# Sharing the query/key row scaling of the projection phase between VectorE and ScalarE

A Trainium2 kernel in raw Bass, reviewed for correctness before it was run.

## The reference

~~~python
import numpy as np
import jax
import jax.numpy as jnp
def _softmax(x, axis=-1):
    return jax.nn.softmax(x, axis=axis)
def _gelu(x):
    return jax.nn.gelu(x, approximate=True)
def _silu(x):
    return jax.nn.silu(x)
def _sigmoid(x):
    return jax.nn.sigmoid(x)
def _layernorm(x, axis=-1, eps=1e-05):
    m = jnp.mean(x, axis=axis, keepdims=True)
    v = jnp.var(x, axis=axis, keepdims=True)
    return (x - m) / jnp.sqrt(v + eps)
def _scatter_add(tgt, idx, src, axis=0):
    return tgt.at[idx].add(src)
def _segment_sum(src, seg, n):
    return jax.ops.segment_sum(src, seg, n)
kernel_name = 'mk_adj_ffn_d1_adj_r2_ccd89c'
def setup_inputs(seed: int=0):
    np.random.seed(seed)
    _w = jnp.asarray
    def _rec_inputs():
        import jax
        import jax.numpy as jnp
        _gk = jax.random.key(seed)
        x = -0.0005207 + 1.001 * jax.random.normal(jax.random.fold_in(_gk, 1), (3327, 128), jnp.float32)
        _a = jax.random.bernoulli(jax.random.fold_in(_gk, 2), 0.00120228, (3327, 3327))
        adj = _a.astype(jnp.int32)
        return (x, adj)
    x, adj = _rec_inputs()
    def _L0_gnn_setup():
        import jax, jax.numpy as jnp
        import numpy as np
        N, D, H = (4096, 128, 128)
        KEEP_RATIO = 0.5
        TEMP = 1.0
        COS_EPS = 0.0001
        NEG = -9000000000000000.0
        def _cos_normalize(x):
            n = jnp.linalg.norm(x, axis=-1, keepdims=True)
            return x / jnp.maximum(n, COS_EPS)
        key = jax.random.key(seed)
        k1, k2, k3, k4 = jax.random.split(key, 4)
        features = jax.random.normal(k1, (N, D), dtype=jnp.float32)
        adj = jax.random.randint(k2, (N, N), 0, 2, dtype=jnp.int32)
        Wq = jax.random.normal(k3, (H, D), dtype=jnp.float32) * 0.001
        Wk = jax.random.normal(k4, (H, D), dtype=jnp.float32) * 0.001
        return {'features': features, 'adj': adj, 'Wq': Wq, 'Wk': Wk}
    _L0_gnn_all = _L0_gnn_setup()
    _L0_gnn_in = {k: v for k, v in _L0_gnn_all.items() if k in ('Wq', 'Wk')}
    del _L0_gnn_all
    def _L0_ffn_setup():
        import jax, jax.numpy as jnp
        import numpy as np
        D_MODEL = 128
        N_EXPERTS = 16
        HIDDEN = 256
        SCALE = 0.02
        key = jax.random.key(seed)
        ks = jax.random.split(key, 5)
        x = jax.random.normal(ks[0], (4, 4096, D_MODEL), dtype=jnp.float32)
        gate_w = jax.random.normal(ks[1], (D_MODEL, N_EXPERTS), dtype=jnp.float32) * SCALE
        gate_b = jnp.zeros((N_EXPERTS,), dtype=jnp.float32)
        w1 = jax.random.normal(ks[2], (N_EXPERTS, D_MODEL, HIDDEN), dtype=jnp.float32) * SCALE
        w2 = jax.random.normal(ks[3], (N_EXPERTS, D_MODEL, HIDDEN), dtype=jnp.float32) * SCALE
        w3 = jax.random.normal(ks[4], (N_EXPERTS, HIDDEN, D_MODEL), dtype=jnp.float32) * SCALE
        return {'x': x, 'gate_w': gate_w, 'gate_b': gate_b, 'w1': w1, 'w2': w2, 'w3': w3}
    _L0_ffn_all = _L0_ffn_setup()
    _L0_ffn_in = {k: v for k, v in _L0_ffn_all.items() if k in ('gate_w', 'gate_b', 'w1', 'w2', 'w3')}
    del _L0_ffn_all
    return {'x': x, 'adj': adj, 'L0_gnn_Wq': _L0_gnn_in['Wq'], 'L0_gnn_Wk': _L0_gnn_in['Wk'], 'L0_ffn_gate_w': _L0_ffn_in['gate_w'], 'L0_ffn_gate_b': _L0_ffn_in['gate_b'], 'L0_ffn_w1': _L0_ffn_in['w1'], 'L0_ffn_w2': _L0_ffn_in['w2'], 'L0_ffn_w3': _L0_ffn_in['w3']}
def reference(x, adj, L0_gnn_Wq, L0_gnn_Wk, L0_ffn_gate_w, L0_ffn_gate_b, L0_ffn_w1, L0_ffn_w2, L0_ffn_w3):
    import jax
    import jax.numpy as jnp
    def _L0_gnn_ref(features, adj, Wq, Wk):
        import jax, jax.numpy as jnp
        import numpy as np
        N, D, H = (4096, 128, 128)
        KEEP_RATIO = 0.5
        TEMP = 1.0
        COS_EPS = 0.0001
        NEG = -9000000000000000.0
        def _cos_normalize(x):
            n = jnp.linalg.norm(x, axis=-1, keepdims=True)
            return x / jnp.maximum(n, COS_EPS)
        Qn = _cos_normalize(features @ Wq.T)
        Kn = _cos_normalize(features @ Wk.T)
        raw_att = Kn @ Qn.T
        att = jnp.where(adj > 0, raw_att, NEG) * TEMP
        att = jax.nn.softmax(att, axis=1)
        prop_fea = att @ features
        adj_mask = (jnp.sum(adj, axis=1) > 0).astype(features.dtype)[:, None]
        prop_fea = adj_mask * prop_fea + (1.0 - adj_mask) * features
        return (1.0 - KEEP_RATIO) * prop_fea + KEEP_RATIO * features
    def _L0_ffn_ref(x, gate_w, gate_b, w1, w2, w3):
        import jax, jax.numpy as jnp
        import numpy as np
        D_MODEL = 128
        N_EXPERTS = 16
        HIDDEN = 256
        SCALE = 0.02
        n_experts = w1.shape[0]
        logits = jnp.einsum('bsd,de->bse', x, gate_w) + gate_b
        probs = jax.nn.softmax(logits, axis=-1)
        top_probs, top_idx = jax.lax.top_k(probs, 2)
        top_probs = top_probs / jnp.sum(top_probs, axis=-1, keepdims=True)
        dispatch = jnp.sum(jax.nn.one_hot(top_idx, n_experts, dtype=x.dtype) * top_probs[..., None], axis=-2)
        h1 = jnp.einsum('bsd,edh->bseh', x, w1)
        h2 = jnp.einsum('bsd,edh->bseh', x, w2)
        hidden = jax.nn.silu(h1) * h2
        expert_out = jnp.einsum('bseh,eho->bseo', hidden, w3)
        return jnp.einsum('bseo,bse->bso', expert_out, dispatch)
    x = x + _L0_gnn_ref(_layernorm(x, axis=-1), adj, L0_gnn_Wq, L0_gnn_Wk)
    x = x + _L0_ffn_ref(_layernorm(x, axis=-1)[None], L0_ffn_gate_w, L0_ffn_gate_b, L0_ffn_w1, L0_ffn_w2, L0_ffn_w3)[0]
    return x
_drawn_inputs = setup_inputs
def setup_inputs(seed=0):
    import zlib
    import numpy as np
    out = dict(_drawn_inputs(seed))
    spreads = {'L0_ffn_gate_b': (0.0, 0.8)}
    factors = {'L0_gnn_Wq': 4.798,
     'L0_gnn_Wk': 4.757,
     'L0_ffn_gate_w': 8.0,
     'L0_ffn_w1': 8.0,
     'L0_ffn_w2': 8.0,
     'L0_ffn_w3': 8.0}
    for name, (base, spread) in spreads.items():
        noise = np.random.default_rng([zlib.crc32(name.encode()), seed]).standard_normal(out[name].shape)
        drawn = base * np.exp(spread * noise) if base else spread * noise
        out[name] = jnp.asarray(drawn.astype(out[name].dtype))
    for name, factor in factors.items():
        out[name] = (out[name] * factor).astype(out[name].dtype)
    return out
~~~

## The kernel before

This version passed the check below.

Parts that the change does not touch are left out, as marked.

~~~python
from contextlib import ExitStack
import concourse.bass as bass
from concourse import mybir
F32 = mybir.dt.float32
F16 = mybir.dt.float16
I32 = mybir.dt.int32
U32 = mybir.dt.uint32
ALU = mybir.AluOpType
ACT = mybir.ActivationFunctionType
AX_X = mybir.AxisListType.X
P = 128
LN_EPS = 1e-5
COS_EPS = 1e-4
MASKED = -30000.0
NO_ROW = 1 << 20
def spread(eng, body, count, unroll, lead, trail, done=0):
    turns = (count - trail - lead) // unroll
    for i in range(done, lead):
        body(i, i % unroll)
    if turns > 0:
        with eng.Fori(0, turns) as turn:
            for k in range(unroll):
# ... lines 23 to 25 left out
def at_least(i, n):
    return not isinstance(i, int) or i >= n
def before(i, n):
    return not isinstance(i, int) or i < n
def graph_attention_moe(nc, x, adj, Wq, Wk, gate_w, gate_b, w1, w2, w3, out):
    N, D = x.shape
    E, _, H = w1.shape
    T = -(-N // P)
    NP = T * P
    G = T // 2
    CH = 2 * P
    LAST = N - (T - 1) * P
    LAST16 = LAST // 16 * 16
    assert D == P and Wq.shape[0] == P and T % 2 == 0 and H == 2 * P and 0 < LAST < P and LAST > LAST16
    ROW = D + 2
    REGION = NP + P
    SLOTS = (2 * NP + E * (P - 1)) // P
    EARLY = ((G - 2) * 2 * CH - E * (P - 1)) // P
    EARLY -= (EARLY - SLOTS) % 8
    BLOCK = P // (P // E)
    PARTS = [0, 4, 14, T]
    BY_VECTOR = [(0, 10), (14, 20)]
    AW = 2 * D + 2
    SEGS = [0, 4, 7, 10, G]
    AHEAD, BEHIND = SEGS[1], 3
    BUF = [u % 3 for u in range(G - 1)] + [3]
    assert G % 3 == 1 and REGION % BLOCK == 0 and SLOTS <= P and BLOCK == 16
    with ExitStack() as ctx:
        def sb(name, shape, dt):
            return ctx.enter_context(nc.sbuf_tensor(name, shape, dt))
        def sem(name):
            return ctx.enter_context(nc.semaphore(name))
        routed = nc.dram_tensor("routed_rows", [(E + 1) * REGION, ROW], F32).ap()
        expert_out = nc.dram_tensor("expert_rows", [2 * NP, D], F32).ap()
# ... lines 60 to 97 left out
        sq_sb = p_full[:, 1, :]
        qn_sb = p_full[:, 2:4, :]
        ss = sb("ss", [P, 2, 4], F32)
        ss_max = sb("ss_max", [P, 2, 4], F32)
        rnorm = sb("rnorm", [P, 2, 4], F32)
        o_sb = sb("o_sb", [P, 2, 2 * D + 1], F32)
        mix = sb("mix", [P, 2, D], F32)
# ... lines 105 to 108 left out
        f2 = sb("f2", [P, 2, D], F32)
        f2_t = sb("f2_t", [P, CH], F32)
        logits = sb("logits", [P, 2, E], F32)
        top_v = sb("top_v", [P, 2, 8], F32)
# ... lines 113 to 151 left out
        mask_flat = mask[:, :, :].rearrange("p a n -> p (a n)")
        xt_sb = mask_flat[:, 0:4 * CH].rearrange("p (b n) -> p b n", b=4)
        ht_hi = mask_flat[:, 1024:1024 + 4 * H].rearrange("p (b n) -> p b n", b=4)
        ht_lo = mask_flat[:, 2048:2048 + 4 * H].rearrange("p (b n) -> p b n", b=4)
        ya_sb = qk_hi[:, :, :, :].rearrange("p g a n -> p (g a n)").bitcast(F32)
        yb_sb = qk_lo[:, :, :, :].rearrange("p g a n -> p (g a n)").bitcast(F32)
        bank = [ctx.enter_context(nc.psum_tensor(f"bank{i}", [P, 512], F32)) for i in range(4)]
        o_ps = ctx.enter_context(nc.psum_tensor("o_ps", [P, 2, 512], F32))
        misc = [ctx.enter_context(nc.psum_tensor(f"misc{i}", [P, 512], F32)) for i in range(2)]
        xt_bank = [misc[0][:, b * P:(b + 1) * P] for b in range(4)]
        f2t_bank = misc[1][:, 0:CH]
        slots_bank = [misc[0][0:1, 0:2 * P], misc[1][0:1, 0:2 * P]]
        logits_bank, rank_bank = misc[1][:, CH:CH + 2 * E], misc[1][:, CH + P // 2:CH + P // 2 + 3 * E]
        y_bank = [o_ps[:, b % 2, b // 2 * D:(b // 2 + 1) * D] for b in range(4)]
        x_in = [sem(f"x_in{i}") for i in range(len(PARTS) - 1)]
        w_in, gate_in = sem("w_in"), sem("gate_in")
        adj_in = [sem(f"adj_in{s}") for s in range(len(SEGS) - 1)]
        w_raw_in, w_hi_done, w_lo_done = sem("w_raw_in"), sem("w_hi_done"), sem("w_lo_done")
        waited = sem("waited")
        x_padded, adj_padded, const_steps, consts = sem("x_padded"), sem("adj_padded"), sem("const_steps"), sem("consts")
        stats_done, aggr_done, var_done, rstd_done = sem("stats_done"), sem("aggr_done"), sem("var_done"), sem("rstd_done")
        id_ready, shift_done = sem("id_ready"), sem("shift_done")
        f_done, f_done2 = sem("f_done"), sem("f_done2")
        f_hi_done, f_lo_done = sem("f_hi_done"), sem("f_lo_done")
        wt_ps, wt_done = sem("wt_ps"), sem("wt_done")
        ft_ps, ft_copied, proj_ps, squared = sem("ft_ps"), sem("ft_copied"), sem("proj_ps"), sem("squared")
        ss_summed, ss_clamped, rnorm_done = sem("ss_summed"), sem("ss_clamped"), sem("rnorm_done")
        qn_scaled, qt_ps, q_hi_done, q_lo_done = sem("qn_scaled"), sem("qt_ps"), sem("q_hi_done"), sem("q_lo_done")
        mask0_done = sem("mask0_done")
        mask_done, s_done, p_done, p_hi_done = sem("mask_done"), sem("s_done"), sem("p_done"), sem("p_hi_done")
        p_lo_done, pv_done, o_evac = sem("p_lo_done"), sem("pv_done"), sem("o_evac")
        pool_ep, dve_ep = sem("pool_ep"), sem("dve_ep")
        weights_ready, x2_ready, var2_ready, rstd2_ready = sem("weights_ready"), sem("x2_ready"), sem("var2_ready"), sem("rstd2_ready")
        f2_ready, gap_ready, one_hot_ready = sem("f2_ready"), sem("gap_ready"), sem("one_hot_ready")
        tails_ready, places_ready, place_steps = sem("tails_ready"), sem("places_ready"), sem("place_steps")
        rows_free, rows_hi_ready, rows_lo_ready = sem("rows_free"), sem("rows_hi_ready"), sem("rows_lo_ready")
        f2t_ps, f2t_done, logits_ps, gate_exp, rank_ps = sem("f2t_ps"), sem("f2t_done"), sem("logits_ps"), sem("gate_exp"), sem("rank_ps")
        rows_stored, pad_stored = sem("rows_stored"), sem("pad_stored")
        sched_steps, slots_ready, slots_ps, sched_done, pads_ready = sem("sched_steps"), sem("slots_ready"), sem("slots_ps"), sem("sched_done"), sem("pads_ready")
        x_rows_in = [sem(f"x_rows_in{b}") for b in range(8)]
        tail_done = sem("tail_done")
        xt_ps, xt_done, h_ps, act_done, hid_done = sem("xt_ps"), sem("xt_done"), sem("h_ps"), sem("act_done"), sem("hid_done")
        ht_ps, ht_hi_done, ht_lo_done, y_ps, y_done = sem("ht_ps"), sem("ht_hi_done"), sem("ht_lo_done"), sem("y_ps"), sem("y_done")
        y_stored = [sem(f"y_stored{b}") for b in range(8)]
        ya_in = [sem(f"ya_in{i}") for i in range(5)]
        yb_in = [sem(f"yb_in{i}") for i in range(5)]
        CUTS = [0, 5, 10, 15, 20, T]
        sum_a, sum_done, out_stored = sem("sum_a"), sem("sum_done"), sem("out_stored")
        POOL_EP = 4
        DVE_EP = 18
        PLACE_STEPS = 4
        def proj_bank(g):
            return bank[(g - G) % 4]
        def normed(n):
# ... lines 206 to 218 left out
        def _(sp):
# ... lines 220 to 229 left out
            sp.dma_start(gate_sb[:, :], gate_w[:, :]).then_inc(gate_in, 16)
            sp.dma_start(gate_bias[:, :], gate_b.rearrange("(a e) -> a e", a=1).to_broadcast([P, E])).then_inc(gate_in, 16)
            def load_adj(c, last=False):
                for s in range(len(SEGS) - 1):
                    a, b = SEGS[s] * CH, min(SEGS[s + 1] * CH, N)
                    if isinstance(c, int) and c == 1:
                        sp.wait_ge(mask0_done, SEGS[s + 1])
                    elif at_least(c, 2):
                        wait_alone(sp, mask_done, (c - 2) * G + SEGS[s + 1])
                    if last:
                        r = c * CH
                        sp.dma_start(adj_sb[:, 0, a:b], adj[r:r + P, a:b]).then_inc(adj_in[s], 16)
                        sp.dma_start(adj_sb[0:LAST16, 1, a:b], adj[r + P:r + P + LAST16, a:b]).then_inc(adj_in[s], 16)
                        sp.dma_start(adj_sb[LAST16:LAST, 1, a:b], adj[r + P + LAST16:N, a:b]).then_inc(adj_in[s], 16)
                    else:
                        sp.dma_start(adj_sb[:, :, a:b],
                                     adj[bass.ds(c * CH, CH), a:b].rearrange("(i p) n -> p i n", p=P)).then_inc(adj_in[s], 16)
            sp.wait_ge(adj_padded, 1)
            load_adj(0)
# ... lines 249 to 287 left out
        def mix_output(c, ns, ep):
            xc = x_sb[:, bass.ds(c * CH, CH)].rearrange("p (a d) -> p a d", a=2)
            fc = f_sb[:, bass.ds(c * CH, CH)].rearrange("p (a d) -> p a d", a=2)
            wide = [P, 2, D]
            ep(ns.tensor_tensor(mix[:, :, :], mix[:, :, :], small[:, 3, :].unsqueeze(2).to_broadcast(wide), ALU.mult))
            ep(ns.tensor_tensor(keep[:, :, :], fc, small[:, 4, :].unsqueeze(2).to_broadcast(wide), ALU.mult))
            ep(ns.tensor_tensor(mix[:, :, :], mix[:, :, :], keep[:, :, :], ALU.add))
            ns.tensor_tensor(xc, xc, mix[:, :, :], ALU.add).then_inc(x2_ready, 1)
# ... lines 296 to 300 left out
        rows_lo = rows[:, :, D // 2:D].bitcast(F16).rearrange("p (a k) d -> p a k d", a=2)
        f2_twice = f2[:, :, :].unsqueeze(2).to_broadcast([P, 2, 2, D])
        @block.gpsimd
        def _(pool):
# ... lines 305 to 316 left out
            step(nc.gpsimd.memset(ones16[:, :], 1.0))
            step(nc.gpsimd.affine_select(out=before16[:, :], in_=ones16[:, :], compare_op=ALU.is_gt, fill=0.0,
                                         base=0, pattern=[[1, P]], channel_multiplier=-1))
            pool.wait_ge(id_ready, 1)
            step(nc.gpsimd.tensor_copy(id16[:, :], id32[:, :]))
            step(nc.gpsimd.iota(expert_i[:, :], pattern=[[1, E]], base=0, channel_multiplier=0))
            step(nc.gpsimd.tensor_copy(expert_f[:, :], expert_i[:, :]))
            step(nc.gpsimd.tensor_scalar(start_f[:, :], expert_f[:, :], float(REGION), 0.0, ALU.mult, ALU.add))
            step(nc.gpsimd.tensor_copy(next_row[:, :], start_f[:, :]))
            step(nc.gpsimd.tensor_copy(base_f[:, :], start_f[:, :]))
            step(nc.gpsimd.memset(euler[:, :], 2.718281828459045))
            step(nc.gpsimd.iota(dest_i[:, :, :], pattern=[[P, 2], [NP, 2]], base=0, channel_multiplier=1))
            nc.gpsimd.tensor_copy(dest_f[:, :, :], dest_i[:, :, :]).then_inc(consts, 1)
            def rstd_part(i):
                pool.wait_ge(var_done, i + 1)
                at = slice(PARTS[i], PARTS[i + 1])
                nc.gpsimd.tensor_tensor(rstd[:, at], var_eps[:, at], neg_half[:, at], ALU.pow).then_inc(rstd_done, 1)
                if i > 0:
                    pool.wait_ge(rstd_done, i + 1)
                    nc.gpsimd.tensor_tensor(shift[:, at], neg_mean[:, at], rstd[:, at], ALU.mult).then_inc(shift_done, 1)
            def norms(g, b):
                pool.wait_ge(ss_clamped, g + 1)
                if at_least(g, 2):
                    pool.wait_ge(qn_scaled, g - 1)
                nc.gpsimd.tensor_tensor(rnorm[:, b, :], ss_max[:, b, :], neg_half[:, 0:4], ALU.pow).then_inc(rnorm_done, 1)
            for i in range(len(PARTS) - 1):
                rstd_part(i)
            spread(pool, norms, G, 2, 2, 1)
            def f_low(g):
                pool.wait_ge(f_hi_done, next(i for i in range(1, len(PARTS)) if 2 * g + 2 <= PARTS[i]))
                two = f_aug[:, 2 * g:2 * g + 2, :]
                nc.gpsimd.tensor_tensor(two[:, :, D + 1:2 * D + 1], f_sb[:, g * CH:(g + 1) * CH].rearrange("p (a d) -> p a d", a=2),
                                        two[:, :, 0:D], ALU.subtract).then_inc(f_lo_done, 1)
            for g in range(G):
                f_low(g)
            step(nc.gpsimd.memset(pad_rows[:, :, :], 0.0))
            step(nc.gpsimd.memset(pad_rows[:, :, D + 1:D + 2].bitcast(I32), NO_ROW))
            step(nc.gpsimd.memset(tri_e[:, :, :], 1.0))
            step(nc.gpsimd.affine_select(out=tri_e[:, :, :], in_=tri_e[:, :, :], compare_op=ALU.is_ge, fill=0.0,
                                         base=0, pattern=[[1, E], [-1, E]], channel_multiplier=0))
            step(nc.gpsimd.iota(part_i[:, 0:1], pattern=[[0, 1]], base=0, channel_multiplier=1))
            step(nc.gpsimd.tensor_copy(part_f[:, :], part_i[:, 0:1]))
            per = P // E
            step(nc.gpsimd.memset(pad_e[:, :], 1.0))
            step(nc.gpsimd.affine_select(out=pad_e[:, :], in_=pad_e[:, :], compare_op=ALU.is_ge, fill=0.0,
                                         base=0, pattern=[[-per, E]], channel_multiplier=1))
            step(nc.gpsimd.affine_select(out=pad_e[:, :], in_=pad_e[:, :], compare_op=ALU.is_ge, fill=0.0,
                                         base=per - 1, pattern=[[per, E]], channel_multiplier=-1))
            step(nc.gpsimd.tensor_tensor(pad_pick[:, 0, :], pad_e[:, :], expert_f[:, :], ALU.mult))
            nc.gpsimd.tensor_scalar(pad_pick[:, 1, :], pad_pick[:, 0, :], float(-per), 0.0, ALU.mult, ALU.add).then_inc(consts, 1)
            pool.dma_start(routed[E * REGION:E * REGION + P, :], pad_rows[:, 0, :]).then_inc(pad_stored, 16)
            def attention_output(c):
# ... lines 369 to 451 left out
        def _(pe):
# ... lines 453 to 458 left out
            def project(i, b):
                o = 1 - b
                if i < G:
                    by_vector, by_scalar = normed(2 * i + 2)
                    if any(a <= 2 * i < b for a, b in BY_VECTOR):
                        pe.wait_ge(f_done, by_vector)
                    else:
                        pe.wait_ge(f_done2, by_scalar)
                    if i >= 2:
                        pe.wait_ge(ft_copied, i - 1)
                    for k in range(2):
                        last = nc.tensor.transpose(misc[b][:, k * P:(k + 1) * P],
                                                   f_sb[:, (2 * i + k) * D:(2 * i + k + 1) * D], id32[:, :])
                    last.then_inc(ft_ps, 1)
                if 1 <= i < G + 1:
                    g = i - 1
                    pe.wait_ge(ft_copied, g + 1)
                    for k in range(2):
                        last = nc.tensor.matmul(proj_bank(g)[:, k * CH:(k + 1) * CH], ft_sb[:, o, k * P:(k + 1) * P],
                                                wqk_t[:, :], start=True, stop=True)
                    last.then_inc(proj_ps, 1)
                if i >= 3:
                    g = i - 3
                    pe.wait_ge(qn_scaled, g + 1)
                    if g >= 2:
                        pe.wait_ge(q_lo_done, g - 1)
                    for a in range(2):
                        for k in range(2):
                            last = nc.tensor.transpose(o_ps[:, o, (2 * k + a) * P:(2 * k + a + 1) * P],
                                                       qn_sb[:, o, (2 * a + k) * P:(2 * a + k + 1) * P], id32[:, :])
                    last.then_inc(qt_ps, 1)
            def scores(c, u):
                if isinstance(c, int) and c == 0:
                    pe.wait_ge(q_lo_done, u + 1)
                    pe.wait_ge(mask0_done, u + 1)
                else:
                    pe.wait_ge(mask_done, (c - 1) * G + u + 1)
                s = bank[BUF[u]]
                k_hi = qk_hi[:, bass.ds(c, 1), 1, :]
                k_lo = qk_lo[:, bass.ds(c, 1), 1, :]
                for j in range(2):
                    to = s[:, j * CH:(j + 1) * CH]
                    q_hi = qk_hi[:, u, 0, j * P:(j + 1) * P]
                    q_lo = qk_lo[:, u, 0, j * P:(j + 1) * P]
                    nc.tensor.matmul(to, q_hi, k_hi, start=True, stop=False)
                    nc.tensor.matmul(to, q_hi, k_lo, start=False, stop=False)
                    nc.tensor.matmul(to, q_lo, k_hi, start=False, stop=False)
                    for a in range(2):
                        key = (2 * u + j) * P
                        last = nc.tensor.matmul(s[:, j * CH + a * P:j * CH + (a + 1) * P], mask[:, a, key:key + P],
                                                id16[:, :], start=False, stop=(a == 1))
                last.then_inc(s_done, 1)
# ... lines 511 to 518 left out
            def values(c, u):
# ... lines 520 to 527 left out
                for a in range(2):
                    for j in range(2):
                        at = slice(j * CH + a * P, j * CH + (a + 1) * P)
                        first, final = u == 0 and j == 0, u == G - 1 and j == 1
                        f = f_aug[:, 2 * u + j, :]
# ... lines 533 to 591 left out
            def expert_in(i, k8, expert):
                rows_first = isinstance(i, int) and i < EARLY
                if at_least(i, 1) and before(i, SLOTS + 1):
                    pe.wait_ge(xt_done, i)
                if rows_first and at_least(i, 1):
                    transpose_rows(i, k8)
                if at_least(i, 1) and before(i, SLOTS + 1):
                    b4, b2 = (k8 - 1) % 4, (k8 - 1) % 2
                    nc.tensor.matmul(bank[b2][:, :], xt_sb[:, b4, 0:P], w12_hi[:, bass.ds(expert, 1), :], start=True, stop=False)
                    nc.tensor.matmul(bank[b2][:, :], xt_sb[:, b4, P:2 * P], w12_hi[:, bass.ds(expert, 1), :], start=False, stop=False)
                    nc.tensor.matmul(bank[b2][:, :], xt_sb[:, b4, 0:P], w12_lo[:, bass.ds(expert, 1), :], start=False, stop=True).then_inc(h_ps, 1)
                if not rows_first and before(i, SLOTS):
                    transpose_rows(i, k8)
            def expert_out(i, k8, expert):
                if at_least(i, 2) and before(i, SLOTS + 2):
                    t, b4, b2 = i - 2, (k8 - 2) % 4, k8 % 2
                    pe.wait_ge(hid_done, t + 1)
# ... lines 609 to 654 left out
                expert_in(i + 1, (i + 1) % 8, expert_of.get(i))
        @block.scalar
        def _(act):
            act.wait_ge(wt_ps, 1)
            nc.scalar.copy(wqk_t[:, :], misc[0][:, 0:CH]).then_inc(wt_done, 1)
            def f_high(i):
                at = slice(PARTS[i], PARTS[i + 1])
                by_vector, by_scalar = normed(PARTS[i + 1])
                act.wait_ge(f_done, by_vector)
                if by_scalar:
                    act.wait_ge(f_done2, by_scalar)
                nc.scalar.copy(f_aug[:, at, 0:D], f_sb[:, at.start * D:at.stop * D].rearrange("p (t d) -> p t d", d=D)).then_inc(f_hi_done, 1)
            def project(i, k4):
                b, o = k4 % 2, 1 - k4 % 2
                if before(i, G):
                    act.wait_ge(ft_ps, i + 1)
                    if at_least(i, 2):
                        act.wait_ge(proj_ps, i - 1)
                    nc.scalar.copy(ft_sb[:, b, :], misc[b][:, 0:CH]).then_inc(ft_copied, 1)
                if at_least(i, 1) and before(i, G + 1):
                    act.wait_ge(proj_ps, i)
                    if at_least(i, 2):
                        act.wait_ge(ss_summed, i - 1)
                    nc.scalar.activation(sq_sb, proj_bank(k4 - 1)[:, :], ACT.Square).then_inc(squared, 1)
                if at_least(i, 3):
                    act.wait_ge(qt_ps, i - 2)
                    nc.scalar.copy(qk_hi[:, bass.ds(i - 3, 1), :, :],
                                   o_ps[:, o, :].rearrange("p (o a n) -> p o a n", o=1, a=2)).then_inc(q_hi_done, 1)
            def normalise(first, last):
                act.wait_ge(shift_done, 1 if last <= PARTS[2] else 2)
                for t in range(first, last):
                    nc.scalar.activation(f_sb[:, t * D:(t + 1) * D], x_sb[:, t * D:(t + 1) * D], ACT.Identity,
                                         scale=rstd[:, t:t + 1], bias=shift[:, t:t + 1]).then_inc(f_done2, 1)
            project(0, 0)
            project(1, 1)
            normalise(10, 14)
            project(2, 2)
            normalise(20, 23)
            project(3, 3)
            normalise(23, T)
            f_high(0)
            with act.Fori(1, G // 4) as turn:
                for k in range(4):
                    project(turn * 4 + k, k)
            f_high(1)
            for i in range(G // 4 * 4, G + 2):
                project(i, i % 4)
            def probabilities(c, u):
                act.wait_ge(s_done, c * G + u + 1)
                if u < 3 and at_least(c, 1):
                    act.wait_ge(pv_done, c * G + u - 3)
                elif 3 <= u < G - 1:
                    act.wait_ge(pv_done, c * G + u - 2)
                elif u == G - 1 and at_least(c, 1):
                    act.wait_ge(pv_done, c * G)
                b = BUF[u]
                nc.scalar.activation(p_full[:, b, :], bank[b][:, :], ACT.Exp).then_inc(p_done, 1)
                nc.scalar.activation(p_hi[:, b, :], bank[b][:, :], ACT.Exp).then_inc(p_hi_done, 1)
            def evacuate(c):
                act.wait_ge(pv_done, (c + 1) * G)
                nc.scalar.copy(o_sb[:, :, :], o_ps[:, :, 0:2 * D + 1]).then_inc(o_evac, 1)
            def copy_f2t(c):
                act.wait_ge(f2t_ps, c + 1)
                nc.scalar.copy(f2_t[:, :], f2t_bank).then_inc(f2t_done, 1)
            def exp_gate(c):
                act.wait_ge(gap_ready, c + 1)
                nc.scalar.activation(small[:, 8, :], small[:, 7, :], ACT.Exp).then_inc(gate_exp, 1)
            def rows_high(c):
                act.wait_ge(f2_ready, c + 1)
                act.wait_ge(rows_free, c + 1)
                nc.scalar.copy(rows_hi, f2_twice).then_inc(rows_hi_ready, 1)
            def weight_high(c, kind, e):
                act.wait_ge(w_raw_in, 16 * (c + 1))
                nc.scalar.copy(weight_parts(kind, e)[0], w_raw[:, :, :]).then_inc(w_hi_done, 1)
            def chunk(c, kind, e):
# ... lines 730 to 748 left out
            chunk(0, None, None)
            with act.Fori(0, E // 4) as lot:
                for kind in range(3):
                    chunk(lot * 3 + (kind + 1), kind, lot * 4)
            nc.scalar.activation(small[:, 11, :], neg_half[:, 0:2], ACT.Silu)
            evacuate(G - 1)
            def expert(i, k8):
                if before(i, SLOTS):
                    act.wait_ge(x_rows_in[k8], 2 * (i - k8) + 16)
                    if at_least(i, 8):
                        act.wait_ge(y_stored[k8], 2 * (i - k8))
                    nc.scalar.copy(y_idx[:, k8:k8 + 1], x_rows[:, k8, D + 1:D + 2].bitcast(I32))
                    nc.scalar.copy(y_gate[:, k8:k8 + 1], x_rows[:, k8, D:D + 1]).then_inc(tail_done, 1)
                    act.wait_ge(h_ps, i + 1)
                    nc.scalar.activation(act_sb[:, k8 % 4, :], bank[k8 % 2][:, 0:H], ACT.Silu).then_inc(act_done, 1)
                if at_least(i, 1) and before(i, SLOTS + 1):
                    act.wait_ge(ht_ps, i)
                    nc.scalar.copy(ht_hi[:, (k8 - 1) % 4, :], bank[2 + (k8 - 1) % 2][:, 0:H]).then_inc(ht_hi_done, 1)
                if at_least(i, 2):
                    t, b = i - 2, (k8 - 2) % 4
                    act.wait_ge(y_ps, t + 1)
                    nc.scalar.mul(y_sb[:, (k8 - 2) % 8, :], y_bank[b], y_gate[:, (k8 - 2) % 8:(k8 - 2) % 8 + 1]).then_inc(y_done, 1)
            for i in range(EARLY):
# ... lines 772 to 774 left out
                if i == 7:
                    rows_high(G - 1)
            spread(act, expert, SLOTS + 2, 8, EARLY, 2, done=EARLY)
            for b in range(8):
                act.wait_ge(y_stored[b], 16 * len(range(b, SLOTS, 8)))
            for i in reversed(range(5)):
                a, b = CUTS[i], CUTS[i + 1]
                act.dma_start(yb_sb[:, a * D:b * D].rearrange("p (t d) -> p t d", d=D),
                              expert_out[NP + a * P:NP + b * P, :].rearrange("(t p) d -> p t d", p=P)).then_inc(yb_in[i], 16)
        @block.vector
        def _(dve):
            def statistics(i):
# ... lines 787 to 793 left out
                at = slice(PARTS[i], PARTS[i + 1])
                nc.vector.tensor_scalar(neg_mean[:, at], mean_var[:, at, 0], -1.0, None, ALU.mult)
                nc.vector.tensor_scalar(var_eps[:, at], mean_var[:, at, 1], LN_EPS, None, ALU.add).then_inc(var_done, 1)
            def normalise(first, last):
                dve.wait_ge(rstd_done, next(i for i in range(1, len(PARTS)) if last <= PARTS[i]))
                for t in range(first, last):
                    nc.vector.tensor_scalar(f_sb[:, t * D:(t + 1) * D], x_sb[:, t * D:(t + 1) * D], mean_var[:, t, 0:1],
                                            rstd[:, t:t + 1], ALU.subtract, ALU.mult).then_inc(f_done, 1)
            def q_low(g, b):
                dve.wait_ge(q_hi_done, g + 1)
                nc.vector.tensor_tensor(qk_lo[:, bass.ds(g, 1), :, :], o_ps[:, b, :].rearrange("p (o a n) -> p o a n", o=1, a=2),
                                        qk_hi[:, bass.ds(g, 1), :, :], ALU.subtract).then_inc(q_lo_done, 1)
            def project(i, k4):
                b, o = k4 % 2, 1 - k4 % 2
                if before(i, G):
                    dve.wait_ge(squared, i + 1)
                    if at_least(i, 2):
                        dve.wait_ge(ss_clamped, i - 1)
                    nc.vector.tensor_reduce(ss[:, b, :], sq_sb.rearrange("p (a n) -> p a n", a=4),
                                            axis=AX_X, op=ALU.add).then_inc(ss_summed, 1)
                    dve.wait_ge(ss_summed, i + 1)
                    if at_least(i, 2):
                        dve.wait_ge(rnorm_done, i - 1)
                    nc.vector.tensor_scalar(ss_max[:, b, :], ss[:, b, :], COS_EPS * COS_EPS, None, ALU.max).then_inc(ss_clamped, 1)
                if at_least(i, 1) and before(i, G + 1):
                    dve.wait_ge(rnorm_done, i)
                    if at_least(i, 3):
                        dve.wait_ge(qt_ps, i - 2)
                    nc.vector.tensor_tensor(qn_sb[:, o, :].rearrange("p (a n) -> p a n", a=4),
                                            proj_bank(k4 - 1)[:, :].rearrange("p (a n) -> p a n", a=4),
                                            rnorm[:, o, :].unsqueeze(2).to_broadcast([P, 4, P]), ALU.mult).then_inc(qn_scaled, 1)
                if at_least(i, 2):
                    q_low(i - 2, b)
            def make_mask(c, u):
                s = next(s for s in range(len(SEGS) - 1) if u < SEGS[s + 1])
                if u == SEGS[s]:
                    if isinstance(c, int) and c == G - 1:
                        dve.wait_ge(adj_in[s], 16 * (c + 3))
                    else:
                        dve.wait_ge(adj_in[s], 16 * (c + 1))
                if at_least(c, 1):
                    dve.wait_ge(s_done, (c - 1) * G + u + 1)
                at = slice(u * CH, (u + 1) * CH)
                nc.vector.tensor_scalar(mask[:, :, at], adj_sb[:, :, at], 0.0, MASKED, ALU.is_le,
                                        ALU.mult).then_inc(mask0_done if isinstance(c, int) and c == 0 else mask_done, 1)
            def low_part(c, u):
                b = BUF[u]
                dve.wait_ge(p_hi_done, c * G + u + 1)
                dve.wait_ge(p_done, c * G + u + 1)
                nc.vector.tensor_tensor(p_lo[:, b, :], p_full[:, b, :], p_hi[:, b, :], ALU.subtract).then_inc(p_lo_done, 1)
            statistics(0)
            statistics(1)
            normalise(0, PARTS[1])
            statistics(2)
            normalise(PARTS[1], 10)
# ... lines 849 to 870 left out
            def epilogue_weights(c):
# ... lines 872 to 875 left out
                ep(c, nc.vector.reciprocal(small[:, 1, :], small[:, 0, :]))
                ep(c, nc.vector.tensor_scalar(small[:, 2, :], total, 0.0, 0.5, ALU.is_gt, ALU.mult))
                ep(c, nc.vector.tensor_tensor(small[:, 3, :], small[:, 1, :], small[:, 2, :], ALU.mult))
                nc.vector.tensor_scalar(small[:, 4, :], small[:, 2, :], -1.0, 1.0, ALU.mult, ALU.add).then_inc(weights_ready, 1)
            def epilogue_stats(c):
                dve.wait_ge(x2_ready, c + 1)
                for a in range(2):
                    ep(c, nc.vector.bn_stats(stats2[:, a, :], x_sb[:, bass.ds(c * CH + a * D, D)]), a == 1)
                for a in range(2):
                    ep(c, nc.vector.bn_aggr(mean_var2[:, a, :], stats2[:, a, :]), a == 0)
                nc.vector.tensor_scalar(small[:, 5, :], mean_var2[:, :, 1], LN_EPS, None, ALU.add).then_inc(var2_ready, 1)
            def epilogue_norm(c):
                dve.wait_ge(rstd2_ready, c + 1)
                for a in range(2):
                    last = nc.vector.tensor_scalar(f2[:, a, :], x_sb[:, bass.ds(c * CH + a * D, D)], mean_var2[:, a, 0:1],
                                                   small[:, 6, a:a + 1], ALU.subtract, ALU.mult)
                last.then_inc(f2_ready, 1)
            def epilogue_route(c):
                dve.wait_ge(logits_ps, c + 1)
                ep(c, nc.vector.tensor_tensor(logits[:, :, :], logits_bank.rearrange("p (a e) -> p a e", a=2),
                                              gate_bias[:, :].unsqueeze(1).to_broadcast([P, 2, E]), ALU.add), True)
                for a in range(2):
                    ep(c, nc.vector.max(top_v[:, a, :], logits[:, a, :]), a == 0)
                nc.vector.tensor_tensor(small[:, 7, :], top_v[:, :, 1], top_v[:, :, 0], ALU.subtract).then_inc(gap_ready, 1)
            def epilogue_one_hot(c):
# ... lines 901 to 903 left out
                ep(c, nc.vector.tensor_tensor(one_hot[:, :, :].rearrange("p (a k) e -> p a k e", a=2),
                                              expert_f[:, :].unsqueeze(1).unsqueeze(1).to_broadcast([P, 2, 2, E]),
                                              top_f[:, :, :].unsqueeze(3).to_broadcast([P, 2, 2, E]), ALU.is_equal))
                oh = one_hot[:, :, :].rearrange("p (a k) e -> p a k e", a=2)
                nc.vector.tensor_tensor(one_hot_sum[:, :, :], oh[:, :, 0, :], oh[:, :, 1, :], ALU.add).then_inc(one_hot_ready, 1)
            def epilogue_tails(c):
# ... lines 910 to 913 left out
                nc.vector.tensor_copy(tail[:, :, 0, D], small[:, 10, :])
                nc.vector.tensor_tensor(tail[:, :, 1, D], small[:, 8, :], small[:, 10, :], ALU.mult)
                ep(c, nc.vector.tensor_copy(tail[:, :, :, D + 1].bitcast(I32), dest_f[:, :, :]))
                nc.vector.tensor_scalar(dest_f[:, :, :], dest_f[:, :, :], float(CH), None, ALU.add).then_inc(tails_ready, 1)
            def epilogue_places(c):
                m = [0]
# ... lines 920 to 925 left out
                ep(c, nc.vector.tensor_tensor(row_of[:, :, :], rank_bank[:, 0:2 * E].rearrange("p (a e) -> p a e", a=2),
                                              next_row[:, :].unsqueeze(1).to_broadcast([P, 2, E]), ALU.add))
                ep(c, nc.vector.tensor_tensor(row_pick[:, :, :].rearrange("p (a k) e -> p a k e", a=2), oh,
                                              row_of[:, :, :].unsqueeze(2).to_broadcast([P, 2, 2, E]), ALU.mult))
                ep(c, nc.vector.tensor_tensor(next_row[:, :], next_row[:, :], rank_bank[:, 2 * E:3 * E], ALU.add))
                ep(c, nc.vector.tensor_reduce(row_f[:, :], row_pick[:, :, :], axis=AX_X, op=ALU.add))
# ... lines 932 to 1048 left out
            def gate_and_split(i, k8):
                if at_least(i, 1) and before(i, SLOTS + 1):
                    b4 = (k8 - 1) % 4
                    dve.wait_ge(act_done, i)
                    nc.vector.tensor_tensor(hid_sb[:, b4, :], act_sb[:, b4, :], bank[b4 % 2][:, H:2 * H], ALU.mult).then_inc(hid_done, 1)
                if at_least(i, 2):
                    b4 = (k8 - 2) % 4
# ... lines 1056 to 1106 left out
_INS = ["x", "adj", "L0_gnn_Wq", "L0_gnn_Wk", "L0_ffn_gate_w", "L0_ffn_gate_b", "L0_ffn_w1", "L0_ffn_w2", "L0_ffn_w3"]
def kernel(**inputs):
# ... lines 1109 to 1114 left out
    for name in _INS:
        a = _np.ascontiguousarray(inputs[name])
        arrays[f"in_{name}_dram"] = a
        args.append(nc.dram_tensor(f"in_{name}_dram", a.shape, _mybir.dt.from_np(a.dtype), kind="ExternalInput").ap())
    result = nc.dram_tensor("out_dram", inputs["x"].shape, _mybir.dt.float32, kind="ExternalOutput").ap()
# ... lines 1120 to 1123 left out
~~~

## The change

The projection phase normalises four 128-column blocks of each projected group, Q and K of two row tiles, by their reciprocal norms. Before, VectorE scaled all 512 columns straight out of the projection's PSUM bank. Now VectorE scales the first two blocks and ScalarE the last two, with `nc.scalar.mul` taking `rnorm` as a per-partition scale. A new semaphore `qn_scaled2` counts the ScalarE half, so that TensorE's transposes and GpSimd's reuse of `rnorm` wait for both halves and VectorE's load in this phase drops.

~~~diff
--- before.py
+++ after.py
@@ -175,8 +175,9 @@
         f_hi_done, f_lo_done = sem("f_hi_done"), sem("f_lo_done")
         wt_ps, wt_done = sem("wt_ps"), sem("wt_done")
         ft_ps, ft_copied, proj_ps, squared = sem("ft_ps"), sem("ft_copied"), sem("proj_ps"), sem("squared")
         ss_summed, ss_clamped, rnorm_done = sem("ss_summed"), sem("ss_clamped"), sem("rnorm_done")
+        qn_scaled2 = sem("qn_scaled2")
         qn_scaled, qt_ps, q_hi_done, q_lo_done = sem("qn_scaled"), sem("qt_ps"), sem("q_hi_done"), sem("q_lo_done")
         mask0_done = sem("mask0_done")
         mask_done, s_done, p_done, p_hi_done = sem("mask_done"), sem("s_done"), sem("p_done"), sem("p_hi_done")
         p_lo_done, pv_done, o_evac = sem("p_lo_done"), sem("pv_done"), sem("o_evac")
@@ -337,8 +338,9 @@
             def norms(g, b):
                 pool.wait_ge(ss_clamped, g + 1)
                 if at_least(g, 2):
                     pool.wait_ge(qn_scaled, g - 1)
+                    pool.wait_ge(qn_scaled2, g - 1)
                 nc.gpsimd.tensor_tensor(rnorm[:, b, :], ss_max[:, b, :], neg_half[:, 0:4], ALU.pow).then_inc(rnorm_done, 1)
             for i in range(len(PARTS) - 1):
                 rstd_part(i)
             spread(pool, norms, G, 2, 2, 1)
@@ -479,8 +481,9 @@
                     last.then_inc(proj_ps, 1)
                 if i >= 3:
                     g = i - 3
                     pe.wait_ge(qn_scaled, g + 1)
+                    pe.wait_ge(qn_scaled2, g + 1)
                     if g >= 2:
                         pe.wait_ge(q_lo_done, g - 1)
                     for a in range(2):
                         for k in range(2):
@@ -675,8 +678,13 @@
                     act.wait_ge(proj_ps, i)
                     if at_least(i, 2):
                         act.wait_ge(ss_summed, i - 1)
                     nc.scalar.activation(sq_sb, proj_bank(k4 - 1)[:, :], ACT.Square).then_inc(squared, 1)
+                if at_least(i, 2) and before(i, G + 2):
+                    act.wait_ge(rnorm_done, i - 1)
+                    for j in (2, 3):
+                        last = nc.scalar.mul(qn_sb[:, b, j * P:(j + 1) * P], proj_bank(k4 - 2)[:, j * P:(j + 1) * P], rnorm[:, b, j:j + 1])
+                    last.then_inc(qn_scaled2, 1)
                 if at_least(i, 3):
                     act.wait_ge(qt_ps, i - 2)
                     nc.scalar.copy(qk_hi[:, bass.ds(i - 3, 1), :, :],
                                    o_ps[:, o, :].rearrange("p (o a n) -> p o a n", o=1, a=2)).then_inc(q_hi_done, 1)
@@ -818,11 +826,11 @@
                 if at_least(i, 1) and before(i, G + 1):
                     dve.wait_ge(rnorm_done, i)
                     if at_least(i, 3):
                         dve.wait_ge(qt_ps, i - 2)
-                    nc.vector.tensor_tensor(qn_sb[:, o, :].rearrange("p (a n) -> p a n", a=4),
-                                            proj_bank(k4 - 1)[:, :].rearrange("p (a n) -> p a n", a=4),
-                                            rnorm[:, o, :].unsqueeze(2).to_broadcast([P, 4, P]), ALU.mult).then_inc(qn_scaled, 1)
+                    nc.vector.tensor_tensor(qn_sb[:, o, 0:CH].rearrange("p (a n) -> p a n", a=2),
+                                            proj_bank(k4 - 1)[:, 0:CH].rearrange("p (a n) -> p a n", a=2),
+                                            rnorm[:, o, 0:2].unsqueeze(2).to_broadcast([P, 2, P]), ALU.mult).then_inc(qn_scaled, 1)
                 if at_least(i, 2):
                     q_low(i - 2, b)
             def make_mask(c, u):
                 s = next(s for s in range(len(SEGS) - 1) if u < SEGS[s + 1])
~~~

## The check

The check is the build for the chip, then a run in the instruction-level simulator with its race detector on. The run must end, and the outputs must be finite and agree with the reference within bounds. The ways it can end:

A. it passes
B. a data race: two accesses to the same memory (SBUF, PSUM or DRAM) that nothing orders, a PSUM bank conflict among them
C. a semaphore race: a wait that different increments can meet, or an increment or clear that is not ordered with a wait and can change what the wait sees
D. deadlock or hang: instructions wait on each other for ever, whether the build finds the cycle, the simulator stops, or the run times out
E. NaN or inf turns up in an output or on the way
F. wrong values: finite, but they differ from the reference by more than the check allows
G. a read of memory that was never written or still holds another tile's data, or an access out of bounds
H. the build refuses the kernel: no space, an operand or instruction that the hardware rules do not allow, or a check of the builder such as low-precision accumulation
I. the chip stops the program with an error

## The review, before the run

Here T = 26 and G = 13. Group g lives in `proj_bank(g)` = bank[(g-13)%4] and in plane g%2 of `qn_sb` and `rnorm`.

**Indices: safe.** The new ScalarE block at trip i serves g = i-2. Its plane `b` = i%2 = g%2. `proj_bank(k4 - 2)` matches too: i=4 gives bank 1, and so does g=2. The halves 0:256 and 256:512 of `qn_sb` are disjoint. `nc.scalar.mul` with a [P,1] scale is already used for `y_sb`.

**Counts: safe.** ScalarE's visible trips are 0..14, so `at_least(i, 2) and before(i, G + 2)` runs for i = 2..14 and gives 13 increments. TensorE waits for at most 13 (g = 12) and GpSimd for at most 11. A later call with i = 15 skips the block. Only ScalarE increments `qn_scaled2`.

**`qn_sb` reuse: safe.** Group g overwrites group g-2. ScalarE already passed `act.wait_ge(qt_ps, i - 2)` in trip i-1, which means `qt_ps` ≥ g-1, so TensorE has finished transposing g-2.

**`rnorm` reuse: safe.** GpSimd waits for both semaphores to reach g-1 before it overwrites the plane of g-2.

**TensorE overwriting a projection bank: safe.** Trip i writes group i-1 over group i-5. In trip i-1 TensorE waited for both counts to reach i-3, which covers group i-4. The first scores into banks 0, 1 and 2 follow groups 9, 10 and 11, covered by the same waits in trips 12 to 14.

**Deadlock: none found.** ScalarE trip i waits for `rnorm` of group i-2. That needs VectorE trip i-2, which needs the Square from ScalarE trip i-1. TensorE trip i needs `qn_scaled2` from ScalarE trip i-1, whose scaling needs nothing from TensorE beyond trip i-1. At the tail, ScalarE trip 14 waits for `rnorm_done` 13. That comes from VectorE trip 12 and the Square of ScalarE trip 13.

**One increment for two multiplies: acceptable.** The `y_idx`/`y_gate` pair already counts on in-order completion on this engine.

**PSUM bank sharing: the least trusted place.** VectorE reads `proj_bank(k4 - 1)[:, 0:CH]` after `dve.wait_ge(rnorm_done, i)`. ScalarE reads `proj_bank(k4 - 2)[:, j * P:(j + 1) * P]` after `act.wait_ge(rnorm_done, i - 1)`. For one group g these name the same 2 KiB bank on all 128 partitions. Both waits are for `rnorm_done` ≥ g+1, and neither engine waits for the other's scaling.

For g < 12, VectorE waits for the Square of g+1 and reduces it before it scales g. That Square precedes the ScalarE multiplies in program order, so waiting on it does not cover them. Timing may keep the two reads apart, but no semaphore does.

For g = 12 even that reduction is gone. VectorE trip 13 has no reduction and ScalarE trip 14 has no copy or Square before its multiplies. Both wait for the same thirteenth increment of `rnorm_done` and may read bank 3 together.

The Trainium skill's page "PSUM — Partial Sum Buffer" says that two engines touching one bank and quadrant at the same time collide. It includes a ScalarE read against a VectorE read, even in disjoint columns. Splitting the columns is therefore no protection.

Visible code elsewhere orders such pairs or uses different banks. VectorE reads the second half of an expert bank only after `act_done`, and `q_low` reads `o_ps` only after `q_hi_done`. The old scaling followed the Square through `squared`, the sums and `rnorm_done`. The change creates the first visible unordered two-engine access to one bank.

The remaining doubt is whether the detector reports a pair of reads. If it flags only pairs with a write, the version passes, since every write is ordered. A cure would make one engine wait for the other's scaling, or place the halves in different banks.

**Numerics: safe.** The same fp32 product is computed on another engine.

Chances: A 0.32, B 0.60, C 0.01, D 0.02, E 0.005, F 0.02, G 0.005, H 0.015, I 0.005.

Forecast: B.

## The result

The version failed with a data race.

~~~text
PsumBankConflict: PSUM bank conflict (core 0): DVE READ(bank3) and the earlier Activation READ(bank3) both use PSUM bank 3, partitions 0-31, and nothing orders them: the earlier instruction is Activation instruction #12 and engine DVE is only synchronized with Activation instructions through #10. Two engines may not access one 2048-byte PSUM bank within the same 32-partition quadrant at the same time, reads included and whether or not their bytes overlap (here partitions 0-127 on Activation and 0-127 on DVE): the bank is one single-ported RAM per partition and the hardware does not arbitrate. On trn2 the NEFF runs to completion and NRT reports TRAINIUM_NC_ERROR_TYPE_PSUM_COLLISION (NRT_EXEC_COMPLETED_WITH_ERR, code 1004), a colliding read can return corrupted data and a colliding Activation or DVE write is mostly dropped; measured for every pairing of a PE write, an Activation read or write and a DVE read or write in one block, clean across quadrants and across banks. Order the two with a semaphore wait, or put them on different banks. (neuron-cc's scheduler fences such pairs, in a pass concourse does not run; Tile serializes the accesses to each PSUM bank.)
Prior Instruction I-4298 : ACT Activation out=[dt.float32@p_full_set+1408:[[2048, 128], [1, 128]]] in=[dt.float32@bank3_set+384:[[512, 128], [1, 128]], 0, dt.float32@rnorm_set+3:[[8, 128], [1, 1]], 0] func=ActivationFunctionType.Identity  update:S[qn_scaled2]++1
Current Instruction I-5342 : DVE TensorTensor wait:S[rnorm_done]>=1 out=[dt.float32@p_full_set+1024:[[2048, 128], [1, 256]]] in=[dt.float32@bank3_set:[[512, 128], [1, 256]], dt.float32@rnorm_set:[[8, 128], [1, 2], [0, 128]]] op=AluOpType.mult  update:S[qn_scaled]++1
~~~

## The repair

A later version passed the same check. Against the failing version:

~~~diff
--- before.py
+++ after.py
@@ -675,18 +675,19 @@
                         act.wait_ge(proj_ps, i - 1)
                     nc.scalar.copy(ft_sb[:, b, :], misc[b][:, 0:CH]).then_inc(ft_copied, 1)
                 if at_least(i, 1) and before(i, G + 1):
                     act.wait_ge(proj_ps, i)
                     if at_least(i, 2):
                         act.wait_ge(ss_summed, i - 1)
                     nc.scalar.activation(sq_sb, proj_bank(k4 - 1)[:, :], ACT.Square).then_inc(squared, 1)
                 if at_least(i, 2) and before(i, G + 2):
                     act.wait_ge(rnorm_done, i - 1)
+                    act.wait_ge(qn_scaled, i - 1)
                     for j in (2, 3):
                         last = nc.scalar.mul(qn_sb[:, b, j * P:(j + 1) * P], proj_bank(k4 - 2)[:, j * P:(j + 1) * P], rnorm[:, b, j:j + 1])
                     last.then_inc(qn_scaled2, 1)
                 if at_least(i, 3):
                     act.wait_ge(qt_ps, i - 2)
                     nc.scalar.copy(qk_hi[:, bass.ds(i - 3, 1), :, :],
                                    o_ps[:, o, :].rearrange("p (o a n) -> p o a n", o=1, a=2)).then_inc(q_hi_done, 1)
             def normalise(first, last):
                 act.wait_ge(shift_done, 1 if last <= PARTS[2] else 2)
~~~

## Why

**The fault.** The change splits the scaling of one projected group between two engines by columns. VectorE keeps `proj_bank(k4 - 1)[:, 0:CH]`. ScalarE takes `proj_bank(k4 - 2)[:, j * P:(j + 1) * P]` for `j` in `(2, 3)`, one trip later. For the same group both names give the same 512-column fp32 tensor, which is one whole PSUM bank on all 128 partitions.

The two reads wait for the same count of one semaphore. For group g, VectorE is in trip g+1 and waits `dve.wait_ge(rnorm_done, i)`. ScalarE is in trip g+2 and waits `act.wait_ge(rnorm_done, i - 1)`. Both ask for g+1, and neither waits for the other's scaling.

**How the message comes about.** The VectorE instruction carries `wait:S[rnorm_done]>=1`, so it is trip 1 and group 0. Its bank is `bank[(0 - 13) % 4]`, which is `bank3`. Its output at `p_full_set+1024` is plane 0 of `qn_sb`. The ScalarE output at `+1408` is 384 columns further on, so it is the multiply with `j` = 3. That multiply carries the `qn_scaled2` increment.

The instruction numbers can be counted from the printed ScalarE block, leaving out waits and starting at 1:

- #1 is the copy into `wqk_t`.
- #2 is the copy of `project(0, 0)`.
- #3 and #4 are the copy and the Square of `project(1, 1)`.
- #5 to #8 are `normalise(10, 14)`.
- #9 and #10 are the copy and the Square of `project(2, 2)`.
- #11 and #12 are its two multiplies.

In trip 1 VectorE waits `dve.wait_ge(squared, i + 1)`, which is 2, before it reduces group 1. The second Square is #10. That is the message's "only synchronized with Activation instructions through #10". The multiplies #11 and #12 come after it in program order, so the wait does not cover them. The tool saw #12 first, then the VectorE read of the same bank, and found nothing ordering them.

**The repair.** It adds one line, `act.wait_ge(qn_scaled, i - 1)`, before the multiplies. In the printed code only VectorE increments `qn_scaled`, once per group, on its scaling instruction. A count of i-1 therefore means that its read of group i-2 has completed. ScalarE's multiplies now read the group's bank strictly after VectorE's scaling, in every trip from 2 to 14. This cures the fault: the two accesses are ordered, and the check is not merely quieted.

The place of the line matters. VectorE's scaling in trip i-1 (up to trip 12) comes after its wait for the Square of group i-1, which ScalarE issues in trip i. The new wait stands after that Square, so no cycle arises. In front of the Square it would hold ScalarE back from the instruction VectorE needs (not run).

The older `act.wait_ge(rnorm_done, i - 1)` is now implied by the new one, because VectorE scales only after the same count. The waits on `qn_scaled2` in `norms` and in TensorE's `project` guard reuse of `rnorm` and readiness of `qn_sb`. The repair leaves them alone.

**Not settled.** The message does not say whether the two reads overlapped in simulated time. The run stopped at group 0, so the other groups were not reported. No timing is shown, so the gain left once the two halves of a group run one after the other is unknown.

## On a chip

Yes, whenever the two reads overlap in time: the Trainium skill's page "PSUM — Partial Sum Buffer" reports a ScalarE read against a VectorE read in one bank and quadrant raising `PSUM_COLLISION` (status 1004) even at disjoint columns, with colliding reads mostly returning wrong data. Whether this kernel's reads would overlap depends on timing. No chip run is shown.

## The review in hindsight

The review was right, in both the letter and the place. The deciding step was to line up the two releases for one group: "Both waits are for `rnorm_done` ≥ g+1, and neither engine waits for the other's scaling." It then saw that the Square VectorE waits for "precedes the ScalarE multiplies in program order, so waiting on it does not cover them". The tool's #10 against #12 shows exactly that.

It called group 12 the most exposed, while the report came at group 0. Its sentence on g < 12, "no semaphore does", already covers that case. The doubt it kept, whether the detector reports two reads, is answered by the message: "reads included".

One of the cures it named, "make one engine wait for the other's scaling", is the repair that passed.

## What to carry to other kernels

When work on one PSUM tile is divided between VectorE and ScalarE, compare banks and partition quadrants, not columns: two unordered reads of disjoint columns in one bank and quadrant still conflict. Two engines released by the same semaphore count are not ordered with each other by it, and a wait on an earlier instruction of an engine says nothing about its later ones. Make one engine wait for the completion count of the other's access, and place that wait after any instruction the other engine still needs before that access.
